# A change to a kernel

A Trainium2 kernel in raw Bass. Each change is traced through the code before it is run; then its result is given, and at the end why.

## The kernel

This version passes the check below. Parts that the changes do not touch are left out, as marked.

~~~python
from contextlib import ExitStack, contextmanager
import concourse.bass as bass
import numpy as np
from concourse import mybir
F32 = mybir.dt.float32
BF16 = mybir.dt.bfloat16
F32R = mybir.dt.float32r
I32 = mybir.dt.int32
U32 = mybir.dt.uint32
U8 = mybir.dt.uint8
ALU = mybir.AluOpType
ACT = mybir.ActivationFunctionType
AX = mybir.AxisListType
B, T, D, P = 4, 512, 256, 128
# ... lines 15 to 17 left out
PAIRS = H // 2
# ... lines 19 to 21 left out
DK = 64
F = 1024
EXPERTS, HIDDEN_CHUNKS = 8, F // P
MIX, MIXD = 16, 64
SLOTS, SLOTD = 64, 32
# ... lines 27 to 33 left out
WIDTHS = {
# ... lines 35 to 49 left out
    "L3_ffn": [("hash", 64), ("keys", 64), ("down", 4096), ("up", 4096), ("spread", 2048), ("scale", 1)],
# ... lines 51 to 55 left out
TILES = B * T // P + EXPERTS - 1
HALF_TILES = (TILES + 1) // 2
# ... lines 58 to 64 left out
    return sum(width for _, width in WIDTHS[name])
# ... lines 66 to 75 left out
        for _ in range(products):
# ... lines 77 to 90 left out
class Product:
    def __init__(self, engine, rows, cols, mms, out, finish, split=None):
        self.engine, self.rows, self.cols, self.mms = engine, rows, cols, mms
# ... lines 94 to 100 left out
def finished(eng, p, ps):
    src = ps[0:p.rows, 0:p.cols]
# ... lines 103 to 125 left out
def products(net, table, name="products"):
    owner = [p.engine for p in table]
    with net.block() as (block, sem):
        product_done, act_done, dve_done = sem("product"), sem("finished"), sem("finished")
        @block.tensor
        def _(pe):
            for n, p in enumerate(table):
# ... lines 133 to 136 left out
                for where, lhsT, rhs, start, stop, turn in p.mms:
                    dst = bank[0:p.rows, where] if where is not None else bank[0:p.rows, 0:p.cols]
# ... lines 139 to 159 left out
def cols_out(engine, w, width, src, m, out, finish=COPY, rows=P, n=T, bias=None):
    chunks = src.shape[1]
    terms = [(w[:, k * width + m:k * width + m + rows], src[:, k, :]) for k in range(chunks)]
    return Product(engine, rows, n, summed(terms), out, finish)
# ... lines 164 to 557 left out
def stack_parts(net, jobs, qs, ks, v, values, vbias, rope=None):
    v_engine = ["dve" if vbias is not None else alternate(t) for t in range(NT)]
    square = jobs[0][2] is not None
    outputs = 2 * PAIRS
    by_act = [m % 2 or m // 2 % 2 == 0 for m in range(outputs)]
    by_dve = [m % 2 or m // 2 % 2 == 1 for m in range(outputs)]
    halves = [slice(j * STACK, (j + 1) * STACK) for j in range(2)]
    with ExitStack() as ctx:
# ... lines 566 to 569 left out
        with net.block() as (block, sem):
# ... lines 571 to 577 left out
            def _(pe):
# ... lines 579 to 595 left out
                for m in range(outputs):
# ... lines 597 to 627 left out
            def _(act):
# ... lines 629 to 639 left out
                for m in range(outputs):
# ... lines 641 to 648 left out
            def _(dve):
# ... lines 650 to 665 left out
                for m in range(outputs):
# ... lines 667 to 713 left out
def add_output(net, x, src, chunks, rows, w):
    table = []
    for t in range(NT):
        terms = [(src[0:rows, c, t * P:(t + 1) * P], w[0:rows, c * D:(c + 1) * D]) for c in range(chunks)]
# ... lines 718 to 1112 left out
def L2_xattn(net, W, x, xn, xc, cc, raw_mask, mask_loaded, room, **_):
    with ExitStack() as ctx:
# ... lines 1115 to 1121 left out
        low, up = slice(0, DK), slice(DK, P)
        products_of_heads = ROUND
        for r in range(H // ROUND):
            first = r * ROUND
            with net.block() as (block, sem):
# ... lines 1127 to 1129 left out
                def _(pool):
                    for j, extra in enumerate((up, low)):
                        pool.memset(qb[extra, j:ROUND:2, :].bitcast(F32), 0.0).then_inc(zeroed, 1)
                    pool.wait_ge(zeroed, 2)
                    if r == 0:
                        for j, extra in enumerate((up, low)):
                            pool.memset(kb[extra, j:ROUND:2, :].bitcast(F32), 0.0).then_inc(extra_zeroed, 1)
                        pool.wait_ge(extra_zeroed, 2)
                        for j, extra in enumerate((up, low)):
# ... lines 1139 to 1161 left out
                def _(act):
                    for n in range(products_of_heads):
# ... lines 1164 to 1166 left out
                        for j, (own, other) in enumerate(((low, up), (up, low))):
# ... lines 1168 to 1173 left out
                def _(dve):
                    for n in range(products_of_heads):
# ... lines 1176 to 1178 left out
                        for j, (own, other) in enumerate(((low, up), (up, low))):
# ... lines 1180 to 1195 left out
            many_heads(net, lambda h: [(ka[:, h, :], qa[:, h, :]), (kb[:, h, :], qb[:, h, :])],
                       lambda i: (qb[:, i, :], low if i % 2 else up), lambda kt, u: v[:, kt, u, :], DK,
# ... lines 1198 to 1202 left out
def L2_ffn(net, W, x, xn, xc, xr_d, route_d, b, **_):
    with ExitStack() as ctx:
# ... lines 1205 to 1209 left out
        with net.block() as (block, sem):
            step, mean_done, root_done, rows_done = sem("step"), sem("mean square"), sem("1/root"), sem("rows")
# ... lines 1212 to 1263 left out
                sp.wait_ge(net.routed, 32)
def place_tokens(net, pos, weight, tiles_of, one_hot, rms, gates_d, xr_d, xs_d):
    cols = B * NT
    with ExitStack() as ctx:
        sb = lambda name, shape, dt=F32: net.sbuf(name, shape, dt, ctx=ctx)
        rows, routes = sb("rows", [P, cols, D]), sb("routes", [P, B, 2, NT])
        hot, spot = sb("hot", [P, cols, EXPERTS]), sb("spot", [P, cols, EXPERTS])
        counts, tiles, ends, starts = (sb(name, [P, EXPERTS]) for name in ("counts", "tiles", "ends", "starts"))
        steps, over = sb("steps", [P, cols]), sb("over", [P, EXPERTS, cols])
        posf, past, tilef = sb("posf", [P, cols]), sb("past", [P, TILES, EXPERTS]), sb("tilef", [P, TILES])
        with net.block() as (block, sem):
            step, hot_done, ranks_done, loaded = sem("step"), sem("one-hot"), sem("ranks and counts"), sem("routes")
            rows_loaded, pos_done = sem("rows"), sem("positions")
            @block.sync
            def _(sp):
                sp.dma_start(routes[:, :, :, :], gates_d.rearrange("b p i t -> p b i t")).then_inc(loaded, 16)
                sp.dma_start(rows[:, :, :], xr_d.rearrange("b (t p) d -> p (b t) d", p=P)).then_inc(rows_loaded, 16)
            @block.tensor
            def _(pe):
                pe.wait_ge(hot_done, 1)
                flat = hot[:, :, :].rearrange("p t e -> p (t e)")
                pe.matmul(net.psum[:, 0, 0:P], net.ones_pp, flat, start=True, stop=True)
                for t in range(cols - 1):
                    pe.matmul(net.psum[:, 1, (t + 1) * EXPERTS:P].rearrange("p (t e) -> p t e", e=EXPERTS), net.ones_pp,
                              hot[:, t, :].unsqueeze(1).broadcast_to([P, cols - 1 - t, EXPERTS]), start=t == 0,
                              stop=False, skip_group_check=True)
                mm = pe.matmul(net.psum[:, 1, 0:P], net.earlier, flat, start=False, stop=True, skip_group_check=True)
                mm.then_inc(ranks_done, 1)
                net.keep_warm(pe, 2 * WARM_ROUTER)
            @block.vector
            def _(dve):
                n = 0
                def then(ins):
                    nonlocal n
                    n += 1
                    ins.then_inc(step, 1)
                    dve.wait_ge(step, n)
                dve.wait_ge(loaded, 16)
                dve.tensor_copy(weight[:, :].rearrange("p (b t) -> p b t", b=B), routes[:, :, 1, :])
                dve.tensor_tensor(hot[:, :, :].rearrange("p (b t) e -> p b t e", b=B),
                                  net.iota[:, 0:EXPERTS].unsqueeze(1).unsqueeze(1).broadcast_to([P, B, NT, EXPERTS]),
                                  routes[:, :, 0, :].unsqueeze(3).broadcast_to([P, B, NT, EXPERTS]), ALU.is_equal).then_inc(hot_done, 1)
                then(dve.tensor_scalar(steps[:, :], net.iota[:, 0:cols], float(P), None, ALU.mult))
                dve.wait_ge(ranks_done, 1)
                then(dve.tensor_reduce(counts[:, :], net.psum[:, 0, 0:P].rearrange("p (t e) -> p e t", e=EXPERTS), AX.X, ALU.add))
                then(dve.tensor_tensor(over[:, :, :], counts[:, :].unsqueeze(2).broadcast_to([P, EXPERTS, cols]),
                                       steps[:, :].unsqueeze(1).broadcast_to([P, EXPERTS, cols]), ALU.is_gt))
                then(dve.tensor_reduce(tiles[:, :], over[:, :, :], AX.X, ALU.add))
                then(dve.tensor_copy(ends[:, :], tiles[:, :]))
                for e in range(1, EXPERTS):
                    then(dve.tensor_tensor(ends[:, e:e + 1], ends[:, e:e + 1], ends[:, e - 1:e], ALU.add))
                then(dve.tensor_tensor(starts[:, :], ends[:, :], tiles[:, :], ALU.subtract))
                then(dve.tensor_scalar(starts[:, :], starts[:, :], float(P), None, ALU.mult))
                then(dve.tensor_tensor(spot[:, :, :], net.psum[:, 1, 0:P].rearrange("p (t e) -> p t e", e=EXPERTS),
                                       starts[:, :].unsqueeze(1).broadcast_to([P, cols, EXPERTS]), ALU.add))
                then(dve.tensor_tensor(spot[:, :, :], spot[:, :, :], hot[:, :, :], ALU.mult))
                then(dve.tensor_reduce(posf[:, :], spot[:, :, :], AX.X, ALU.add))
                dve.tensor_copy(pos[:, :], posf[:, :]).then_inc(pos_done, 1)
                then(dve.tensor_tensor(past[:, :, :], ends[:, :].unsqueeze(1).broadcast_to([P, TILES, EXPERTS]),
                                       net.iota[:, 0:TILES].unsqueeze(2).broadcast_to([P, TILES, EXPERTS]), ALU.is_le))
                then(dve.tensor_reduce(tilef[:, :], past[:, :, :], AX.X, ALU.add))
                then(dve.tensor_scalar(tilef[:, :], tilef[:, :], EXPERTS - 1.0, None, ALU.min))
                dve.tensor_copy(tiles_of[:, :], tilef[:, :])
                dve.tensor_scalar(one_hot[:, :, :], tilef[:, :].unsqueeze(2).broadcast_to([P, TILES, P]), net.expert_rows, None,
                                  ALU.is_equal)
            @block.gpsimd
            def _(pool):
                pool.wait_ge(pos_done, 1)
                pool.wait_ge(rows_loaded, 16)
                for c in range(cols):
                    pool.indirect_dma_start(out=xs_d[:, :], out_offset=bass.IndirectOffsetOnAxis(ap=pos[:, c:c + 1], axis=0),
                                            in_=rows[:, c, :], in_offset=None).then_inc(net.scattered, 16)
                pool.wait_ge(net.scattered, 16 * cols)
def expert_tiles(net, rms, tiles_of, one_hot, up_w, down_w, w1, w2, bias_d, xs_d, ys_d):
    with ExitStack() as ctx:
        sb = lambda name, shape, dt=F32: net.sbuf(name, shape, dt, ctx=ctx)
        rows = sb("sorted_rows", [P, TILES, D])
        bias, bias_parts = sb("bias", [P, F + D]), sb("bias_parts", [P, F + D], F32R)
        xt = sb("tokens_c", [P, 2, NC, P])
        h, ht = sb("h", [P, 2, F]), sb("hidden_c", [P, 2, HIDDEN_CHUNKS, P])
        y = sb("y", [P, 2, D])
        shares = [(i, min(i + 6, TILES)) for i in range(0, TILES, 6)]
        with net.block() as (block, sem):
            rows_loaded, bias_loaded, stored = [sem("sorted rows") for _ in shares], sem("biases"), sem("outputs stored")
            high_done, low_done = sem("high part of the biases"), sem("low part of the biases")
            turned_done, xt_done = sem("tokens transposed"), sem("tokens scaled")
            up_done, silu_done = sem("a half of up"), sem("silu of a half")
            flipped, ht_done_a, ht_done_d = sem("a half of hidden transposed"), sem("copied by ScalarE"), sem("copied by VectorE")
            y_done, y_read = sem("down"), sem("output copied")
# ... lines 1353 to 1363 stand in the diff
                def share(n):
                    first, last = shares[n]
# ... lines 1366 to 1383 stand in the diff
                def turn(i):
                    for n, (first, last) in enumerate(shares):
                        if i == first:
                            pe.wait_ge(rows_loaded[n], 16)
                    if i >= 1:
                        pe.wait_ge(xt_done, NC * i)
                    for c in range(NC):
                        mm = pe.transpose(net.psum[:, 7, c * P:(c + 1) * P], rows[:, i, c * P:(c + 1) * P], net.ident)
                    mm.then_inc(turned_done, 1)
                def up(i, half):
                    if half == 0:
                        pe.wait_ge(xt_done, NC * (i + 1))
                        pe.wait_ge(net.up_loaded[i % 2], 16 * (i // 2 + 1))
                    if i >= 2:
                        pe.wait_ge(silu_done, 2 * (i - 2) + half + 1)
                    bank = net.psum[:, 2 * (i % 2) + half, :]
                    at = half * BANK
                    pe.matmul(bank, one_hot[:, i, :], bias_parts[:, at:at + BANK], start=True, stop=False)
                    for c in range(NC):
                        mm = pe.matmul(bank, xt[:, i % 2, c, :], up_w[i % 2][:, c * F + at:c * F + at + BANK], start=False, stop=c == NC - 1)
                    mm.then_inc(up_done, 1)
                def flip(i):
                    for half in range(2):
                        pe.wait_ge(silu_done, 2 * i + half + 1)
                        if i:
                            pe.wait_ge(ht_done_d if half else ht_done_a, i)
                        for f in range(4):
                            at = (4 * half + f) * P
                            mm = pe.transpose(net.psum[:, 4 + half, f * P:(f + 1) * P], h[:, i % 2, at:at + P], net.ident)
                        mm.then_inc(flipped, 1)
                def down(i):
                    pe.wait_ge(net.down_loaded[i % 2], 16 * (i // 2 + 1))
                    if i:
                        pe.wait_ge(y_read, i)
                    bank = net.psum[:, 6, 0:D]
                    pe.matmul(bank, one_hot[:, i, :], bias_parts[:, F:F + D], start=True, stop=False)
                    for f in range(HIDDEN_CHUNKS):
                        if f % 4 == 0:
                            pe.wait_ge(ht_done_d if f else ht_done_a, i + 1)
                        mm = pe.matmul(bank, ht[:, i % 2, f, :], down_w[i % 2][:, f * D:(f + 1) * D], start=False,
                                       stop=f == HIDDEN_CHUNKS - 1)
                    mm.then_inc(y_done, 1)
                turn(0)
                pe.wait_ge(low_done, 1)
                up(0, 0)
                turn(1)
                up(0, 1)
                for i in range(TILES):
                    if i + 1 < TILES:
                        up(i + 1, 0)
                    flip(i)
                    if i + 2 < TILES:
                        turn(i + 2)
                    if i + 1 < TILES:
                        up(i + 1, 1)
                    down(i)
            @block.scalar
            def _(act):
                act.wait_ge(bias_loaded, 16)
                act.activation(bias_parts[:, :], bias[:, :], ACT.Copy).then_inc(high_done, 1)
                def silu(i, half):
                    act.wait_ge(up_done, 2 * i + half + 1)
                    if i >= 2:
# ... lines 1447 to 1452 stand in the diff
                    if i + 1 < TILES:
                        silu(i + 1, 0)
                    act.wait_ge(flipped, 2 * i + 1)
                    if i >= 2:
                        act.wait_ge(y_done, i - 1)
                    act.activation(ht[:, i % 2, 0:4, :], net.psum[:, 4, :].rearrange("p (f n) -> p f n", f=4), ACT.Copy)\
# ... lines 1459 to 1464 stand in the diff
                dve.tensor_tensor(bias_parts[32:64, :], bias[32:64, :], bias_parts[32:64, :].bitcast(F32), ALU.subtract).then_inc(low_done, 1)
                def scale(i):
                    dve.wait_ge(turned_done, i + 1)
                    if i >= 2:
                        dve.wait_ge(up_done, 2 * (i - 1))
                    for c in range(NC):
                        dve.tensor_scalar(xt[:, i % 2, c, :], net.psum[:, 7, c * P:(c + 1) * P], rms[:, c:c + 1], None, ALU.mult)\
                           .then_inc(xt_done, 1)
                scale(0)
                scale(1)
                for i in range(TILES):
                    dve.wait_ge(flipped, 2 * i + 2)
                    if i >= 2:
                        dve.wait_ge(y_done, i - 1)
                    dve.tensor_copy(ht[:, i % 2, 4:8, :], net.psum[:, 5, :].rearrange("p (f n) -> p f n", f=4)).then_inc(ht_done_d, 1)
                    if i + 2 < TILES:
                        scale(i + 2)
                    dve.wait_ge(y_done, i + 1)
                    if i >= 2:
                        dve.wait_ge(stored, 16 * (i - 1))
                    dve.tensor_copy(y[:, i % 2, :], net.psum[:, 6, 0:D]).then_inc(y_read, 1)
def return_tokens(net, pos, weight, ys_d, x_mid, x_late, then_fetch):
    cols = B * NT
    with ExitStack() as ctx:
        mine, all_x = net.sbuf("expert_rows", [P, cols, D], ctx=ctx), net.sbuf("all_x", [P, cols, D], ctx=ctx)
        with net.block() as (block, sem):
            x_loaded, added, stored = sem("x"), sem("added to x"), sem("x stored")
            @block.gpsimd
            def _(pool):
                for c in range(cols):
                    pool.indirect_dma_start(out=mine[:, c, :], out_offset=None, in_=ys_d[:, :],
                                            in_offset=bass.IndirectOffsetOnAxis(ap=pos[:, c:c + 1], axis=0)).then_inc(net.fetched[c // NT], 16)
            @block.vector
            def _(dve):
                dve.wait_ge(x_loaded, 16)
                for c in range(cols):
                    if c % NT == 0:
                        dve.wait_ge(net.fetched[c // NT], 16 * NT)
                    dve.scalar_tensor_tensor(out=all_x[:, c, :], in0=mine[:, c, :], scalar=weight[:, c:c + 1], in1=all_x[:, c, :],
                                             op0=ALU.mult, op1=ALU.add).then_inc(added, 1)
            @block.sync
            def _(sp):
                sp.dma_start(all_x[:, :, :], x_mid.rearrange("b (t p) d -> p (b t) d", p=P)).then_inc(x_loaded, 16)
                for n in range(B):
                    sp.wait_ge(added, NT * (n + 1))
                    sp.dma_start(x_late[n].rearrange("(t p) d -> p t d", p=P), all_x[:, n * NT:(n + 1) * NT, :]).then_inc(stored, 16)
                    if n == B - 1:
                        sp.dma_start(x_late[B].rearrange("(t p) d -> p t d", p=P), all_x[:, n * NT:(n + 1) * NT, :]).then_inc(stored, 16)
                sp.wait_ge(stored, 16 * (B + 1))
                for signal, to, source in then_fetch:
                    sp.dma_start(to, source).then_inc(signal, 16)
def L3_attn(net, W, x, xn, xc, **_):
    def jobs(j, c):
        w, wr = (W["wk"], W["wkr"]) if j else (W["wq"], W["wqr"])
        return chunk_terms(w, xc, c), chunk_terms(wr, xc, c), None
    narrow_attention(net, W, x, xc, xc, HD ** -0.5, True, None, jobs=jobs, rope=(W["cos"], W["sin"]))
def L3_xattn(net, W, x, xn, xc, ct, cc, kmask, b, **_):
    with ExitStack() as ctx:
        sb = lambda name, shape, dt=F32: net.sbuf(name, shape, dt, ctx=ctx)
        q, k = sb("q", [P, NC, T]), sb("k", [P, NC, T])
        raw, keep, gone = sb("raw", [P, T // 4], I32), sb("keep", [P, T]), sb("gone", [P, T])
        table = []
        for c in range(NC):
            table.append(cols_out("act", W["w"], D, xc, c * P, q[:, c, :], ("act", ACT.Relu, W["b"][:, c:c + 1], 1.0)))
            table.append(cols_out("dve", W["w"], D, cc, c * P, k[:, c, :], ("scalar", W["b"][:, c:c + 1], 0.0, ALU.add, ALU.max)))
        products(net, table)
        with net.block() as (block, sem):
            loaded = sem("mask")
            @block.sync
            def _(sp):
                sp.dma_start(raw[:, :], kmask[b].partition_broadcast(P)).then_inc(loaded, 16)
            @block.vector
            def _(dve):
                for c in range(NC):
                    dve.tensor_scalar(k[:, c, :], k[:, c, :], W["d"][:, c:c + 1], None, ALU.mult)
                dve.wait_ge(loaded, 16)
                dve.tensor_scalar(keep[:, :], raw[:, :].bitcast(U8), 0, None, ALU.is_equal)
                dve.tensor_scalar(gone[:, :], raw[:, :].bitcast(U8), 0, MASKED, ALU.not_equal, ALU.mult)
        def finish(dve, t, ps, inverse):
            return dve.scalar_tensor_tensor(out=x[:, t, :], in0=ps, scalar=inverse, in1=x[:, t, :],
                                            op0=ALU.mult, op1=ALU.add)
        wide_attention(net, [q[:, c, :] for c in range(NC)], [k[:, c, :] for c in range(NC)],
                       lambda c: ct[:, c, :], D, False, finish, keep=keep[:, :], gone=gone[:, :])
def L3_ffn(net, W, x, xn, xc, **_):
    with ExitStack() as ctx:
        sb = lambda name, shape, dt=F32: net.sbuf(name, shape, dt, ctx=ctx)
        hc, sim = sb("hc", [SLOTD, 1, T]), sb("sim", [P, NT, SLOTS])
        top, index, indexf = sb("top", [P, NT, 8]), sb("index", [P, NT, 8], U32), sb("indexf", [P, NT, 8])
        e, tot, gate, hit = sb("e", [P, NT, 4]), sb("tot", [P, NT]), sb("gate", [P, NT, SLOTS]), sb("hit", [P, NT, SLOTS])
        parts, gate_c, spread = sb("parts", [P, NT, 2, SLOTS]), sb("gate_c", [P, T], F32R), sb("spread", [P, SLOTS * SLOTD], F32R)
        products(net, [Product("act", SLOTD, T, summed([(W["hash"][:, c * SLOTD:(c + 1) * SLOTD], xc[:, c, :]) for c in range(NC)]),
                               hc[:, 0, :], COPY)])
        products(net, [Product("act", P, SLOTS, summed([(hc[:, 0, t * P:(t + 1) * P], W["keys"][0:SLOTD, :])]), sim[:, t, :], COPY)
                       for t in range(NT)])
        with net.block() as (block, sem):
            step, shifted, exped, ready, turned_done = (sem("step"), sem("values - max"), sem("exp"), sem("gates"),
                                                        sem("gates transposed"))
            spread_done = sem("the matrix that spreads the gates")
            @block.vector
            def _(dve):
                n = 0
                def then(ins):
                    nonlocal n
# ... lines 1568 to 1611 left out
        with net.block() as (block, sem):
            down_done, spread_done, silu_done, weighed = sem("down product"), sem("gates spread"), sem("silu"), sem("weighed")
            @block.tensor
            def _(pe):
                for n in range(chunks):
                    if n >= 2:
                        pe.wait_ge(weighed, n - 1)
                    for c in range(NC):
                        at = c * SLOTS * SLOTD + n * P
                        mm = pe.matmul(net.psum[:, n % 2, :], W["down"][:, at:at + P], xc[:, c, :], start=c == 0, stop=c == 1)
# ... lines 1622 to 1638 left out
        for t in range(NT):
            terms = [(proj[:, c, t * P:(t + 1) * P], W["up"][:, c * D:(c + 1) * D]) for c in range(chunks)]
# ... lines 1641 to 1644 left out
def decoder(nc, x_d, ctx_d, mask_d, mask_t_d, kmask_d, w1_d, w2_d, bias_d, earlier_d, consts_d, select_d, packs_d, ternary_d, kept_d, out_d,
            batches=B):
    with ExitStack() as ctx:
# ... lines 1648 to 1676 left out
        x_loaded, ctx_loaded = (ctx.enter_context(nc.semaphore(name)) for name in ("x_loaded", "context_loaded"))
# ... lines 1678 to 1683 left out
        with net.block() as (block, sem):
            loaded_consts, w_loaded = sem("constants"), sem("L1_ffn's weights")
            raw_select = arenas[1][:, -16 * P:].rearrange("p (i m) -> p i m", m=P)
            cleared, blank_stored = sem("zeros"), sem("zeros stored")
            zeros = room[:, HALF_TILES * D:2 * HALF_TILES * D].rearrange("p (i d) -> p i d", d=D)
            sorted_tiles = kept_d["sorted"].rearrange("(i p) d -> p i d", p=P)
# ... lines 1690 to 1693 left out
            def _(sp):
# ... lines 1695 to 1701 left out
                for at in (0, HALF_TILES):
                    n = min(HALF_TILES, TILES - at)
# ... lines 1704 to 1715 left out
        def change_batch(to=None, source=None):
            output = source is xn
            with net.block() as (block, sem):
                out_ready, turned_done = sem("output copied"), sem("context transposed")
                stored = sem("output stored")
                @block.sync
                def _(sp):
                    if output:
                        sp.wait_ge(out_ready, 1)
                    if to is not None:
                        sp.dma_start(to, source[:, :, :] if output else source).then_inc(stored, 16)
                        sp.wait_ge(stored, 16)
# ... lines 1728 to 1752 left out
        def run_layers(sublayers, x_from, x_to):
            blocks_start = net.turn
            with nc.Fori(0, batches) as b:
                clear_loads()
                for s, name in enumerate(sublayers):
# ... lines 1758 to 1769 left out
                    with ExitStack() as around:
# ... lines 1771 to 1775 left out
                        BODIES[name](net, W, x=x, xn=xn, xc=xc, ct=ct, cc=cc, raw_mask=raw_mask, mask_loaded=mask_loaded, room=room,
                                     kmask=kmask_d, xr_d=kept_d["rows"], route_d=kept_d["routes"], b=b, parts=parts)
# ... lines 1778 to 1784 left out
        with ExitStack() as phase:
            pos, weight = net.sbuf("pos", [P, B * NT], U32, ctx=phase), net.sbuf("weight", [P, B * NT], ctx=phase)
            tiles_of, one_hot = net.sbuf("tiles_of", [P, TILES], I32, ctx=phase), net.sbuf("one_hot", [P, TILES, P], F32R, ctx=phase)
# ... lines 1788 to 1799 left out
            place_tokens(net, pos, weight, tiles_of, one_hot, rms, kept_d["routes"], kept_d["rows"], kept_d["sorted"])
            expert_tiles(net, rms, tiles_of, one_hot, up_w, down_w, w1_d, w2_d, bias_d, kept_d["sorted"], kept_d["answers"])
# ... lines 1802 to 1807 left out
def on_rows(a, rows=P):
# ... lines 1809 to 1829 left out
def pack(i):
# ... lines 1831 to 1845 left out
    packs = {
# ... lines 1847 to 1873 left out
        "L3_ffn": dict(hash=by_chunk(i["L3_ffn_hasher_w"].T), keys=on_rows(i["L3_ffn_keys"].T),
                       down=by_chunk(i["L3_ffn_values_down"].transpose(1, 0, 2).reshape(D, SLOTS * SLOTD)),
                       up=by_chunk(i["L3_ffn_values_up"].reshape(SLOTS * SLOTD, D)), spread=spread,
# ... lines 1877 to 1884 left out
def constants():
# ... lines 1886 to 1897 left out
    expert_rows[0:EXPERTS, 0] = expert_rows[32:32 + EXPERTS, 0] = np.arange(EXPERTS)
# ... lines 1899 to 1907 left out
    for which, places in enumerate(((0, 2), (1,), (0, 1), (2,))):
# ... lines 1909 to 1914 left out
def expert_biases(b1, b2):
    out = np.zeros((P, F + D), np.float32)
    out[0:EXPERTS] = out[32:32 + EXPERTS] = np.concatenate([b1, b2], 1)
# ... lines 1918 to 1931 left out
def kernel(**inputs):
# ... lines 1933 to 1942 left out
    kept = {name: nc.dram_tensor(name, shape, F32, kind="Internal").ap() for name, shape in
            (("x_mid", (B, T, D)), ("x_late", (B + 1, T, D)), ("rows", (B, T, D)), ("routes", (B, P, 2, NT)),
             ("sorted", (TILES * P, D)), ("answers", (TILES * P, D)))}
# ... lines 1946 to 1949 left out
~~~

## The check

Each version is built for the chip and then run in the instruction-level simulator with its race detector on. The run must end, and the outputs must be finite and agree with the reference within bounds. A version can fail by a data race, a semaphore race, a deadlock, NaN or inf, wrong values, a read of memory that it has not written, or a refusal by the build. The simulator fills memory that was never written with NaN and refuses most reads of bytes that still belong to an earlier tile.

## Change 1, to the kernel above

~~~diff
--- before.py
+++ after.py
@@ -1353,11 +1353,13 @@
             @block.sync
             def _(sp):
                 sp.dma_start(bias[:, :], bias_d).then_inc(bias_loaded, 16)
-                def weights(i):
+                def up(i):
                     e = sp.value_load(tiles_of[0:1, i:i + 1], min_val=0, max_val=EXPERTS - 1)
                     if i >= 2:
                         sp.wait_ge(up_done, 2 * (i - 1))
                     sp.dma_start(up_w[i % 2], w1[e]).then_inc(net.up_loaded[i % 2], 16)
+                def down(i):
+                    e = sp.value_load(tiles_of[0:1, i:i + 1], min_val=0, max_val=EXPERTS - 1)
                     if i >= 2:
                         sp.wait_ge(y_done, i - 1)
                     sp.dma_start(down_w[i % 2], w2[e]).then_inc(net.down_loaded[i % 2], 16)
@@ -1366,18 +1368,17 @@
                     sp.dma_start(rows[:, first:last, :], xs_d[first * P:last * P, :].rearrange("(i p) d -> p i d", p=P))\
                       .then_inc(rows_loaded[n], 16)
                 share(0)
-                weights(0)
-                weights(1)
+                up(0)
+                down(0)
+                up(1)
                 for n in range(1, len(shares)):
                     share(n)
-                for i in range(TILES):
-                    if i >= 2:
-                        weights(i)
-                    if i >= 1:
-                        sp.wait_ge(y_read, i)
-                        sp.dma_start(ys_d[(i - 1) * P:i * P, :], y[:, (i - 1) % 2, :]).then_inc(stored, 16)
-                sp.wait_ge(y_read, TILES)
-                sp.dma_start(ys_d[(TILES - 1) * P:TILES * P, :], y[:, (TILES - 1) % 2, :]).then_inc(stored, 16)
+                down(1)
+                up(2)
+                for i in range(2, TILES):
+                    if i + 1 < TILES:
+                        up(i + 1)
+                    down(i)
                 sp.wait_ge(stored, 16 * TILES)
             @block.tensor
             def _(pe):
@@ -1447,6 +1448,9 @@
                         act.wait_ge(flipped, 2 * (i - 2) + half + 1)
                     act.activation(h[:, i % 2, half * BANK:(half + 1) * BANK], net.psum[:, 2 * (i % 2) + half, :], ACT.Silu)\
                        .then_inc(silu_done, 1)
+                def store(i):
+                    act.wait_ge(y_read, i + 1)
+                    act.dma_start(ys_d[i * P:(i + 1) * P, :], y[:, i % 2, :]).then_inc(stored, 16)
                 silu(0, 0)
                 silu(0, 1)
                 for i in range(TILES):
@@ -1459,6 +1463,9 @@
                        .then_inc(ht_done_a, 1)
                     if i + 1 < TILES:
                         silu(i + 1, 1)
+                    if i:
+                        store(i - 1)
+                store(TILES - 1)
             @block.vector
             def _(dve):
                 dve.wait_ge(high_done, 1)
~~~

### Trace

1. The diff, hunk by hunk.
 - SP `weights(i)` becomes `up(i)` and `down(i)`. Each has its own `value_load` of `tiles_of[0:1, i:i + 1]`. They touch `up_w`, `down_w`, `up_done`, `y_done`, `net.up_loaded`, `net.down_loaded`.
 - SP order becomes share(0), up(0), down(0), up(1), shares 1 to 3, down(1), up(2), then up(i+1), down(i) for i from 2. The stores to `ys_d` and the `y_read` waits leave SP; the wait on `16 * TILES` stays.
 - ACT gains `store(i)`: wait `y_read`, DMA `y[:, i % 2, :]` to `ys_d`, increment `stored`.
 - ACT calls `store(i - 1)` at the end of trip i when i is nonzero, and `store(TILES - 1)` after the loop.

2. Coverage. `TILES` is 4*512/128 + 8 - 1 = 23, so the shares are 0–6, 6–12, 12–18, 18–23. Up loads: 0, 1, 2, then i+1 for i = 2..21, giving 3..22. At i = 22 the guard `i + 1 < TILES` skips. Down loads: 0, 1, then 2..22. Each tile is loaded once for both weights, in rising order per parity, so the thresholds `16 * (i // 2 + 1)` count the right load.

3. Can a new up load overwrite weights still in use? `up(i)` keeps `sp.wait_ge(up_done, 2 * (i - 1))`. PE issues the halves in order (0,0), (0,1), (1,0), (1,1) and so on, each incrementing once on its last matmul. For up(2) the value is 2, both halves of tile 0. For up(12) it is 22, tiles 0 to 10. For up(22) it is 42, tiles 0 to 20. The last reader of the same slot is tile i-2. The Trainium skill's page on TensorE states that matmuls start and complete in program order, so that count closes the slot's reads.

4. Can a new down load overwrite early? `down(i)` keeps `sp.wait_ge(y_done, i - 1)`: down(2) waits 1, down(12) waits 11, down(22) waits 21. PE's `down(i-2)` ends with the increment to i-1, after all eight chunks were read. Closed. The first two loads of each buffer have no wait, as their slots have no earlier reader in this block.

5. Is `up_loaded[i % 2]` met by the wrong increment? Load i+2 of the same parity is issued only after `up_done` reaches 2(i+1), which follows PE's own wait for load i. Only one load per parity semaphore is in flight. The same holds for `down_loaded` through `y_done`.

6. Does SP's new order block PE? PE before its loop needs up(0), share 0 and `low_done`. Share 0, up(0), down(0), up(1) and the remaining shares are issued with no wait, and so is down(1). up(2) then waits `up_done` 2, met by PE's up(0,0) and up(0,1). PE trip 0 uses up(1) and down(0), already issued. PE trip 1 uses up(2) and down(1). PE trip i in general needs up(i+1) and down(i). Before up(i+1) SP stands on down(i-1), which needs `y_done` i-2, the product of trip i-3. up(i+1) itself needs `up_done` 2i, met by up(i-1,1) in trip i-2. down(i) needs `y_done` i-1, met in trip i-2. Every dependency points to an earlier trip. At the tail, down(22) needs `y_done` 21 from trip 20. No cycle on SP.

7. Does the store wait on ACT stop something that it depends on? In trip i, ACT has already issued `ht` for tile i and both silus of tile i+1 when `store(i - 1)` waits `y_read` i. That value is DVE's copy of tile i-1, after `y_done` i. PE's `down(i-1)` needs `ht_done_a` i, given by ACT in trip i-1, and `ht_done_d` i. DVE's copy also needs `stored` 16*(i-2) for tile i-1 at least 2, that is stores 0 to i-3, issued by ACT by trip i-2. Just before that copy, DVE runs `scale(i+1)`, needing `turned_done` i+2; PE's `turn(i+1)` is in its trip i-1, ahead of `down(i-1)`. First trips: at i = 0 there is no store; at i = 1 store(0) waits 1; at i = 2 store(1) waits 2. At i = 12 store(11) waits 12. At i = 22 store(21) waits 22, and then store(22) waits 23, with DVE needing `stored` 16*21 = 336 from stores 0 to 20, all issued. Closed without a cycle.

8. Is `y` safe with the store on another engine? DVE writes `y[:, i % 2, :]` and increments `y_read`; ACT waits that count before the DMA. The rewrite for tile i+2 waits `stored` 16*(i+1), covering store(i). The end wait on SP is 16*23 = 368, and exactly 23 stores exist, so `ys_d` is complete before the block ends.

9. Can a different store meet the `stored` wait? Before tile i's copy DVE asks 16*(i-1) while store(i-1) may already be in flight, because it needs only `y_read` i. The Trainium skill's DMA page warns that partial increments of two DMAs sharing one semaphore can fill such a count. In the old lines SP issued store(i-1) after the same `y_read` i and with no `stored` wait between stores. The overlap set, thresholds and single issuing queue are therefore identical; moving the queue from SP to ACT adds no pair in flight. On silicon the hazard exists in both versions. The passing version's check accepted this same pair, so the diff does not create it.

10. Are the new operands legal? `act.dma_start` is a plain fp32 SBUF-to-DRAM copy of 128 partitions by 256 elements with no cast; the Trainium skill's DMA page lists ACT as an HWDGE issuer. `tiles_of` was written in the previous block. SP's `value_load` calls rise from 23 to 46; each value is used by the DMA just after it. Register release inside the builder is not in the printed lines, and no printed limit is exceeded. The local names `up`, `down` are scoped to SP's function and do not touch PE's.

11. Weighing. Slot reuse, ordering and store counts all close. The riskiest new access is ACT's DMA of `y[:, i % 2, :]`, closed by `act.wait_ge(y_read, i + 1)` and DVE's `dve.wait_ge(stored, 16 * (i - 1))`. What remains is the shared `stored` semaphore, unchanged in shape, and register use by the doubled `value_load`. The forecast is that the version passes.

Verdict before the run: it passes the check (chance of passing: 87 in 100).

### Result

The version failed with a semaphore race.

~~~text
SemaphoreRace: DVE (I-9569) waits for semaphore $105 sem_0_5 >= 16, which can be met by Activation (I-9306) (incremented it to 16) and also by Activation (I-9317) (incremented it to 32): on hardware the wait may pass after either.
~~~

## Trying a fix

DVE's `dve.wait_ge(stored, 16 * (i - 1))` at i = 2 wants 16, from ACT's `store(0)`. `store(1)` raises the count to 32 and waits only for `y_read` 2, which DVE gives at i = 1, before that wait. Nothing orders `store(1)` after either DVE's wait or `store(0)`'s increments. Step 9 saw the pair but wrongly called it unchanged. Formerly SP issued up load i behind store i-2; `y_read` i implies `up(i, 1)`, hence that load's arrival. The Trainium skill's DMA page says a semaphore write lands after its engine's earlier writes, so the old order likely came from there. Moving stores to ACT removed it. A repair must order each store after its predecessor's completion; waiting in `store(i)` does so for every i, without another semaphore.

~~~diff
--- before.py
+++ after.py
@@ -1451,4 +1451,6 @@
                 def store(i):
                     act.wait_ge(y_read, i + 1)
+                    if i:
+                        act.wait_ge(stored, 16 * i)
                     act.dma_start(ys_d[i * P:(i + 1) * P, :], y[:, i % 2, :]).then_inc(stored, 16)
                 silu(0, 0)
~~~

Before `store(i)` ACT now waits for `16 * i`, all that stores 0 to i-1 can give, so only one store is in flight. DVE's count of `16 * (i - 1)` then completes before the uncounted store starts. The awaited stores are already issued and need nothing further from ACT, so no cycle arises; SP's total of 368 stands. The remaining risk is another order that the old SP queue gave and that this message hid. Chance of passing: 90 in 100.

The patched version passed the check.

The pass confirms the cure in the check; the patched version was not run on a chip. The try's "must" is too strict: ordering each store after the DVE wait that does not count it, or one semaphore for each slot of `y`, would also meet the rule. Two stores no longer overlap, and ACT is held until the earlier one lands. The run does not test the old order through the up load, which rests partly on the left-out shapes of `up_w` and `w1`.

## Why change 1 failed

The rule is that of a wait for at least a count of DMA increments: an increment that it did not count must be ordered after the wait, or after the increments that it did count. Before the change the second ordering held, likely through the up load queued between two stores.

A chip can be harmed (not run): by the warning that step 9 cites, early engine completions of a second DMA can fill the count, so DVE could overwrite `y` still being read.

The trace in hindsight. Step 9 reached the right wait and even cited the DMA page's warning, then dismissed it: "The overlap set, thresholds and single issuing queue are therefore identical". It compared only the stores with one another and did not check what else had shared SP's queue. The old loop has `weights(i)` between the store of tile i-2 and the store of tile i-1, and PE runs `up(i, 1)` ahead of the `down(i-1)` that leads to the second store. "The passing version's check accepted this same pair" stood in for tracing that chain. "On silicon the hazard exists in both versions" skips it too, so it is unsupported for the old version. Step 9's conclusion "so the diff does not create it" is false: the old version passed the check, and the message names a pair of stores that the diff left unordered.

Step 8 is also false in "covering store(i)": in the failing version a sum of 16*(i+1) may include increments of store(i+1), so it does not prove that store(i) finished. Step 11 repeats the error in "Slot reuse, ordering and store counts all close" in naming DVE's `stored` wait as what closes ACT's DMA of `y`, and in calling the shared semaphore "unchanged in shape". The counts of 23 stores, 368 and 46 `value_load` calls hold.

To carry over. When DMAs that share a semaphore move to another issuing engine, list the other DMAs on the old queue whose completion the next store or the waiter also depended on, and check whether an earlier store was proved only by them.
